# Spectral heat diffusion through an adjacency matrix, residual added, then layer normalisation

A Trainium2 kernel in raw Bass, and a series of changes to it. Each change is traced through the code, then its result is given.

The kernel streams 512 by 512 blocks of `adj` as 64 groups of four 128-row tiles, even groups into `kept` and odd groups into `passing`. Every fp32 operand of the two matrix products is split into a high and a low part, and PE sums three products per tile: `first_product` builds the spectral rows in `y_ps`, and `second_product`, nine groups later, multiplies the transposed tile by the scaled spectrum into `o_ps`. Even groups are transposed by PE from `kept`, odd groups by VectorE from the reloaded `again`; ScalarE makes the high parts, and VectorE and GpSimd make the low parts. VectorE adds each group's `o_ps` to `acc`, which starts as the transposed `x`, and the tail transposes the rows back and normalises them. Each engine runs its own instruction stream, with three trips of a 16-group loop between unrolled ends, and counted semaphores order every hand-over.

## The reference

~~~python
import numpy as np
import jax
import jax.numpy as jnp
def _softmax(x, axis=-1):
    return jax.nn.softmax(x, axis=axis)
def _gelu(x):
    return jax.nn.gelu(x, approximate=True)
def _silu(x):
    return jax.nn.silu(x)
def _sigmoid(x):
    return jax.nn.sigmoid(x)
def _layernorm(x, axis=-1, eps=1e-05):
    m = jnp.mean(x, axis=axis, keepdims=True)
    v = jnp.var(x, axis=axis, keepdims=True)
    return (x - m) / jnp.sqrt(v + eps)
def _scatter_add(tgt, idx, src, axis=0):
    return tgt.at[idx].add(src)
def _segment_sum(src, seg, n):
    return jax.ops.segment_sum(src, seg, n)
kernel_name = 'mk_adj_resnorm_d1_adj_r2_a5696c'
def setup_inputs(seed: int=0):
    np.random.seed(seed)
    _w = jnp.asarray
    def _rec_inputs():
        import jax
        import jax.numpy as jnp
        _gk = jax.random.key(seed)
        x = -0.0005207 + 1.001 * jax.random.normal(jax.random.fold_in(_gk, 1), (4096, 128), jnp.float32)
        _a = jax.random.bernoulli(jax.random.fold_in(_gk, 2), 0.000488281, (4096, 4096))
        _a = jnp.logical_or(_a, jnp.swapaxes(_a, -1, -2))
        _a = jnp.logical_or(_a, jnp.eye(4096, dtype=bool))
        _af = _a.astype(jnp.float32)
        _af = _af * jax.random.uniform(jax.random.fold_in(_gk, 3), (4096, 4096), jnp.float32, 0.05, 5.41998)
        adj = _af
        return (x, adj)
    x, adj = _rec_inputs()
    def _L0_gnn_setup():
        import jax, jax.numpy as jnp
        import numpy as np
        N = 4096
        C = 128
        key = jax.random.key(seed)
        k1, k2, k3 = jax.random.split(key, 3)
        x = jax.random.normal(k1, (N, C), dtype=jnp.float32)
        evals = jax.random.uniform(k2, (N,), dtype=jnp.float32)
        evecs = jax.random.normal(k3, (N, N), dtype=jnp.float32)
        t = jnp.ones((1,), dtype=jnp.float32)
        return {'x': x, 'evals': evals, 'evecs': evecs, 't': t}
    _L0_gnn_all = _L0_gnn_setup()
    _L0_gnn_in = {k: v for k, v in _L0_gnn_all.items() if k in ('evals', 't')}
    del _L0_gnn_all
    return {'x': x, 'adj': adj, 'L0_gnn_evals': _L0_gnn_in['evals'], 'L0_gnn_t': _L0_gnn_in['t']}
def reference(x, adj, L0_gnn_evals, L0_gnn_t):
    import jax
    import jax.numpy as jnp
    def _L0_gnn_ref(x, evals, evecs, t):
        import jax, jax.numpy as jnp
        import numpy as np
        N = 4096
        C = 128
        t_eff = jnp.clip(t[0], 1e-08, None)
        x_spec = jnp.einsum('nk,nc->kc', evecs, x)
        coefs = jnp.exp(-evals * t_eff)[:, None]
        out = jnp.einsum('nk,kc->nc', evecs, coefs * x_spec)
        return out
    x = _layernorm(x + _L0_gnn_ref(x, L0_gnn_evals, adj, L0_gnn_t), axis=-1)
    return x
_drawn_inputs = setup_inputs
def setup_inputs(seed=0):
    import zlib
    import numpy as np
    out = dict(_drawn_inputs(seed))
    spreads = {}
    factors = {}
    for name, (base, spread) in spreads.items():
        noise = np.random.default_rng([zlib.crc32(name.encode()), seed]).standard_normal(out[name].shape)
        drawn = base * np.exp(spread * noise) if base else spread * noise
        out[name] = jnp.asarray(drawn.astype(out[name].dtype))
    for name, factor in factors.items():
        out[name] = (out[name] * factor).astype(out[name].dtype)
    return out
~~~

## The kernel

This version passes the check below.

~~~python
from contextlib import ExitStack
import concourse.bass as bass
from concourse import mybir
F32 = mybir.dt.float32
F32R = mybir.dt.float32r
ALU = mybir.AluOpType
ACT = mybir.ActivationFunctionType
P = 128
Q = 32
W = 512
U = W // P
BUFFERS = 4
KEPT = 8
PASSING = 2
TURN = 16
EPS = 1e-5
T_MIN = 1e-8
def heat_layernorm(nc: bass.Bass, x: bass.AP, adj: bass.AP, evals: bass.AP, t: bass.AP, out: bass.AP):
    N, C = x.shape
    G = N // W
    B = N // W
    GROUPS = B * G
    TILES = GROUPS * U
    LAG = G + 1
    KT = N // P
    TURNS = (GROUPS - LAG) // TURN
    TT = TURN * U
    LEAD = LAG * U
    TAIL = TILES - LEAD
    assert C == P and N % W == 0 and TURN == 2 * G == 2 * KEPT and B % 2 == 0 and LAG % 2 == 1
    def rows(a, g):
        if g % 2 == 0:
            return a.rearrange("(g p u) c -> g p u c", p=P, u=U)[g]
        return a.rearrange("(g u p) c -> g p u c", p=P, u=U)[g]
    adj_by_quadrant = adj.rearrange("(g m r) k -> g r m k", r=Q, m=W // Q)
    with ExitStack() as ctx:
        def sb(name, shape, dt=F32):
            return ctx.enter_context(nc.sbuf_tensor(name, shape, dt))
        def sem(name):
            return ctx.enter_context(nc.semaphore(name))
        kept = sb("kept", [P, KEPT, U, W])
        passing = sb("passing", [P, PASSING, U, W])
        again = sb("again", [P, PASSING, W // Q, P])
        turned = sb("turned", [P, U, W])
        x_hi = sb("x_hi", [P, G, U, C], F32R)
        x_lo = sb("x_lo", [P, G, U, C], F32R)
        acc = sb("acc", [P, G, W])
        a_hi = sb("a_hi", [P, BUFFERS, W], F32R)
        a_lo = sb("a_lo", [P, BUFFERS, W], F32R)
        at_hi = sb("at_hi", [P, BUFFERS, W], F32R)
        at_lo = sb("at_lo", [P, BUFFERS, W], F32R)
        y_sb = sb("y_sb", [P, 2, W])
        s_hi = sb("s_hi", [P, 2, 2, U, C], F32R)
        s_lo = sb("s_lo", [P, 2, 2, U, C], F32R)
        ident = sb("ident", [P, P])
        evals_sb = sb("evals_sb", [KT, 2, P])
        t_sb = sb("t_sb", [KT, 1])
        neg_t = sb("neg_t", [KT, 1])
        coef_rows = sb("coef_rows", [KT, 2, P])
        coef = sb("coef", [P, 2, KT])
        eps_sb = sb("eps_sb", [P, 1])
        stats = sb("stats", [P, U, 6])
        mean_var = sb("mean_var", [P, 2, U, 2])
        std = sb("std", [P, 2, U])
        rstd = sb("rstd", [P, 2, U])
        shift = sb("shift", [P, 2, U])
        y_ps = ctx.enter_context(nc.psum_tensor("y_ps", [P, 2, W], F32))
        o_ps = ctx.enter_context(nc.psum_tensor("o_ps", [P, 2, W], F32))
        at_ps = ctx.enter_context(nc.psum_tensor("at_ps", [P, U, W], F32))
        x_loaded = [sem(f"x_loaded{g}") for g in range(G)]
        kept_loaded = [sem(f"kept_loaded{k}") for k in range(KEPT)]
        passing_loaded = [sem(f"passing_loaded{k}") for k in range(PASSING)]
        again_loaded = [sem(f"again_loaded{k}") for k in range(PASSING)]
        spectrum_loaded = sem("spectrum_loaded")
        out_stored = sem("out_stored")
        ident_zeroed = sem("ident_zeroed")
        ident_ready = sem("ident_ready")
        t_ready = sem("t_ready")
        eps_ready = sem("eps_ready")
        coef_rows_ready = sem("coef_rows_ready")
        coef_transposed = sem("coef_transposed")
        coef_ready = sem("coef_ready")
        x_hi_ready = sem("x_hi_ready")
        x_lo_ready = sem("x_lo_ready")
        x_transposed = sem("x_transposed")
        a_hi_ready = sem("a_hi_ready")
        a_lo_ready_dve = sem("a_lo_ready_dve")
        a_lo_ready_pool = sem("a_lo_ready_pool")
        first_done = sem("first_done")
        at_transposed = sem("at_transposed")
        at_turned = sem("at_turned")
        at_hi_ready = sem("at_hi_ready")
        at_lo_ready_dve = sem("at_lo_ready_dve")
        at_lo_ready_pool = sem("at_lo_ready_pool")
        second_done = sem("second_done")
        acc_written = sem("acc_written")
        y_copied = sem("y_copied")
        y_transposed = sem("y_transposed")
        s_scaled = sem("s_scaled")
        s_hi_ready = sem("s_hi_ready")
        s_ready = sem("s_ready")
        rows_transposed = sem("rows_transposed")
        stats_ready = sem("stats_ready")
        mean_var_ready = sem("mean_var_ready")
        std_ready = sem("std_ready")
        rstd_ready = sem("rstd_ready")
        shift_ready = sem("shift_ready")
        rows_ready = sem("rows_ready")
        def adj_tile(n):
            i = n // U
            return kept[:, i // 2 % KEPT, n % U] if i % 2 == 0 else passing[:, i // 2 % PASSING, n % U]
        def own(m):
            return m // U // 2 * U + m % U + 1
        def odd(m):
            return m // U % 2 == 1
        def on_pool(m):
            return m >= TAIL and odd(m)
        def pool_count(m):
            return sum(on_pool(k) for k in range(TAIL, m + 1))
        def at_tile(m):
            return turned[:, m % U] if on_pool(m) else at_ps[:, m % U]
        def at_hi_tile(m):
            return (a_hi if m >= TAIL and (m - TAIL) // BUFFERS % 2 == 0 else at_hi)[:, m % BUFFERS]
        def at_lo_tile(m):
            return (a_lo if m >= TAIL and (m - TAIL) // BUFFERS % 2 == 0 else at_lo)[:, m % BUFFERS]
        def finished(i):
            return i - LAG - 1 - (GROUPS - G)
        def s_made(i):
            return [(i // G - 1, i % G)] if i % G < 2 and G <= i <= GROUPS + 1 else []
        out_rows = [kept[:, 0:2].rearrange("p k u w -> p (k u) w")[:, g] for g in range(G)]
        block = ctx.enter_context(nc.Block())
        @block.sync
        def _(sp):
            def load_kept(i, turn=0):
                sp.dma_start(kept[:, i // 2 % KEPT], rows(adj, i % G)[:, :, bass.ts(turn * 2 + i // G, W)]
                             ).then_inc(kept_loaded[i // 2 % KEPT], 16)
            def load_passing(i, turn=0):
                sp.dma_start(passing[:, i // 2 % PASSING], rows(adj, i % G)[:, :, bass.ts(turn * 2 + i // G, W)]
                             ).then_inc(passing_loaded[i // 2 % PASSING], 16)
            def load_again(j, turn=0):
                for b in range(U):
                    columns = bass.ds(turn * (2 * W) + (j // G * W + b * P), P)
                    sp.dma_start(again[b * Q:(b + 1) * Q, j // 2 % PASSING], adj_by_quadrant[j % G, :, :, columns]
                                 ).then_inc(again_loaded[j // 2 % PASSING], 16)
            def step(i, turn=0):
                j = i - LAG
                if i % 2 == 1:
                    if 0 <= j and i + 7 < GROUPS:
                        sp.wait_ge(at_transposed, turn * (TT // 2) + own(j * U + U - 1))
                        load_kept(i + 7, turn)
                    if i + 4 < GROUPS:
                        sp.wait_ge(first_done, turn * TT + (i + 1) * U)
                        load_passing(i + 4, turn)
                elif 0 <= j and j + 4 < GROUPS:
                    sp.wait_ge(at_turned, turn * (TT // 2) + own(j * U + U - 1))
                    load_again(j + 4, turn)
            for i in range(LAG + 6):
                if i < G:
                    sp.dma_start(acc[:, i].rearrange("p (u c) -> p u c", u=U), rows(x, i)).then_inc(x_loaded[i], 16)
                if i % 2 == 0:
                    load_kept(i)
                elif i < 4:
                    load_passing(i)
                elif i <= LAG + 2:
                    step(i - 4)
                if i == LAG + 1:
                    load_again(1)
                if i == LAG + 3:
                    load_again(3)
            with sp.Fori(0, TURNS) as turn:
                for i in range(LAG, LAG + TURN):
                    step(i, turn)
            for i in range(LAG + TURNS * TURN, GROUPS + LAG):
                step(i)
            for g in range(G):
                sp.wait_ge(rows_ready, U * (g + 1))
                sp.dma_start(rows(out, g), out_rows[g].rearrange("p (u c) -> p u c", u=U)).then_inc(out_stored, 16)
            sp.wait_ge(out_stored, 16 * G)
        @block.gpsimd
        def _(pool):
            pool.memset(ident[:], 0.0).then_inc(ident_zeroed, 1)
            pool.wait_ge(ident_zeroed, 1)
            pool.affine_select(out=ident[:], in_=ident[:], compare_op=ALU.not_equal, fill=1.0, base=0,
                               pattern=[[-1, P]], channel_multiplier=1).then_inc(ident_ready, 1)
            pool.dma_start(evals_sb[:, 0], evals.rearrange("(k p) -> k p", p=P)).then_inc(spectrum_loaded, 16)
            for b in range(B):
                pool.dma_start(evals_sb[b * U:(b + 1) * U, 1].rearrange("k (b c) -> k b c", c=Q),
                              evals[b * W:(b + 1) * W].rearrange("(b k c) -> k b c", k=U, c=Q)
                              ).then_inc(spectrum_loaded, 16)
            pool.dma_start(t_sb[:], t.rearrange("(a b) -> a b", a=1).to_broadcast([KT, 1])).then_inc(spectrum_loaded, 16)
            def split_low(n, turn=0):
                pool.wait_ge(a_hi_ready, turn * TT + (n + 1))
                pool.tensor_tensor(a_lo[:, n % BUFFERS], adj_tile(n), a_hi[:, n % BUFFERS].bitcast(F32),
                                   ALU.subtract).then_inc(a_lo_ready_pool, 1)
            with pool.Fori(0, TURNS) as turn:
                for n in range(LEAD, LEAD + TT):
                    split_low(n, turn)
            for n in range(LEAD + TURNS * TT, TILES):
                split_low(n)
            for m in range(TAIL, TILES):
                if on_pool(m):
                    pool.wait_ge(at_hi_ready, m + 1)
                    pool.tensor_tensor(at_lo_tile(m), turned[:, m % U], at_hi_tile(m).bitcast(F32),
                                       ALU.subtract).then_inc(at_lo_ready_pool, 1)
        @block.scalar
        def _(act):
            def split_high(n, turn=0):
                i = n // U
                if n % U == 0 and i % 2 == 0:
                    act.wait_ge(kept_loaded[i // 2 % KEPT], turn * 16 + 16 * (i // 2 // KEPT + 1))
                if n % U == 0 and i % 2 == 1:
                    act.wait_ge(passing_loaded[i // 2 % PASSING],
                                turn * (16 * TURN // 2 // PASSING) + 16 * (i // 2 // PASSING + 1))
                if n >= BUFFERS:
                    act.wait_ge(first_done, turn * TT + (n + 1 - BUFFERS))
                act.activation(a_hi[:, n % BUFFERS], adj_tile(n), ACT.Copy).then_inc(a_hi_ready, 1)
            def split_high_transposed(m, turn=0):
                if odd(m):
                    act.wait_ge(at_turned, turn * (TT // 2) + own(m))
                    act.wait_ge(second_done, turn * TT + (m + 1 - (2 * BUFFERS if m >= TAIL else BUFFERS)))
                else:
                    act.wait_ge(at_transposed, turn * (TT // 2) + own(m))
                if TAIL <= m < TAIL + BUFFERS:
                    act.wait_ge(first_done, m + 1 - TAIL + TILES - BUFFERS)
                act.activation(at_hi_tile(m), at_tile(m), ACT.Copy).then_inc(at_hi_ready, 1)
            def copy_y(b, turn=0):
                act.wait_ge(first_done, turn * TT + G * U * (b + 1))
                if b >= 1:
                    act.wait_ge(s_ready, turn * 4 + 2 * b)
                act.activation(y_sb[:, 0], y_ps[:, b % 2], ACT.Copy).then_inc(y_copied, 1)
                act.activation(y_sb[:, 1].rearrange("p (k b c) -> p k b c", k=U, c=Q),
                               y_ps[:, b % 2].rearrange("p (b k c) -> p k b c", k=U, c=Q), ACT.Copy).then_inc(y_copied, 1)
            def split_s_high(b, order, turn=0):
                act.wait_ge(s_scaled, turn * 4 + (2 * b + order + 1))
                if b >= 2:
                    act.wait_ge(second_done, turn * TT + G * U * (b - 1))
                act.activation(s_hi[:, b % 2, order], y_sb[:, order].rearrange("p (u c) -> p u c", u=U), ACT.Copy).then_inc(s_hi_ready, 1)
            def deviation(g):
                act.wait_ge(mean_var_ready, g + 1)
                if g >= 2:
                    act.wait_ge(rstd_ready, g - 1)
                act.activation(std[:, g % 2], mean_var[:, g % 2, :, 1], ACT.Sqrt, bias=eps_sb[:]).then_inc(std_ready, 1)
            def normalise(g, u):
                act.wait_ge(shift_ready, g + 1)
                act.activation(out_rows[g][:, u * C:(u + 1) * C], y_ps[:, g % 2, u * C:(u + 1) * C], ACT.Identity,
                               scale=rstd[:, g % 2, u:u + 1], bias=shift[:, g % 2, u:u + 1]).then_inc(rows_ready, 1)
            def step(i, turn=0):
                j = i - LAG
                for u in range(U):
                    if i < GROUPS:
                        split_high(i * U + u, turn)
                    for b, order in s_made(i):
                        if order == 0 and u == 2:
                            copy_y(b, turn)
                    if j >= 0:
                        split_high_transposed(j * U + u, turn)
                    for b, order in s_made(i - 1):
                        if u == 1:
                            split_s_high(b, order, turn)
                    if u == 1 and finished(i) >= 1:
                        deviation(finished(i) - 1)
                    if u == 3 and finished(i) >= 1:
                        normalise(finished(i) - 1, 0)
                    if u < 3 and finished(i) >= 2:
                        normalise(finished(i) - 2, u + 1)
            for g in range(G):
                act.wait_ge(x_loaded[g], 16)
                act.activation(x_hi[:, g], acc[:, g].rearrange("p (u c) -> p u c", u=U), ACT.Copy).then_inc(x_hi_ready, 1)
                step(g)
                act.wait_ge(x_transposed, g + 1)
                act.wait_ge(x_lo_ready, g + 1)
                act.activation(acc[:, g], at_ps[:, g % U], ACT.Copy).then_inc(acc_written, 1)
            act.wait_ge(spectrum_loaded, 16 * (B + 2))
            act.wait_ge(t_ready, 1)
            act.activation(coef_rows[:], evals_sb[:], ACT.Exp, scale=neg_t[:]).then_inc(coef_rows_ready, 1)
            step(G)
            with act.Fori(0, TURNS) as turn:
                for i in range(LAG, LAG + TURN):
                    step(i, turn)
            act.wait_ge(eps_ready, 1)
            for i in range(LAG + TURNS * TURN, GROUPS + LAG):
                step(i)
            for u in range(1, U):
                normalise(G - 3, u)
            for g in (G - 2, G - 1):
                deviation(g)
                for u in range(U):
                    normalise(g, u)
        @block.vector
        def _(dve):
            dve.memset(eps_sb[:], EPS).then_inc(eps_ready, 1)
            def split_low(n):
                dve.wait_ge(a_hi_ready, n + 1)
                dve.tensor_tensor(a_lo[:, n % BUFFERS], adj_tile(n), a_hi[:, n % BUFFERS].bitcast(F32),
                                  ALU.subtract).then_inc(a_lo_ready_dve, 1)
            def turn_tile(m, turn=0):
                j = m // U
                if m % U == 0:
                    dve.wait_ge(again_loaded[j // 2 % PASSING],
                                turn * (16 * U * TURN // 2 // PASSING) + 16 * U * (j // 2 // PASSING + 1))
                if not on_pool(m):
                    dve.wait_ge(at_lo_ready_dve, turn * TT + (m - U + 1 - pool_count(m - U)))
                k = m % U
                dve.transpose(at_tile(m).rearrange("p (m r) -> p m r", r=Q),
                              again[:, j // 2 % PASSING, :, k * Q:(k + 1) * Q]).then_inc(at_turned, 1)
            def split_low_transposed(m, turn=0):
                dve.wait_ge(at_hi_ready, turn * TT + (m + 1))
                dve.tensor_tensor(at_lo_tile(m), at_tile(m),
                                  at_hi_tile(m).bitcast(F32), ALU.subtract).then_inc(at_lo_ready_dve, 1)
            def accumulate(j, turn=0):
                dve.wait_ge(second_done, turn * TT + U * (j + 1))
                dve.tensor_tensor(acc[:, j % G], o_ps[:, j % 2], acc[:, j % G], ALU.add).then_inc(acc_written, 1)
            def scale_s(b, order, turn=0):
                dve.wait_ge(y_transposed, turn * 4 + (2 * b + order + 1))
                c = coef[:, order, bass.ds(turn * (2 * U) + b * U, U)].unsqueeze(2).to_broadcast([P, U, C])
                dve.tensor_tensor(y_sb[:, order].rearrange("p (u c) -> p u c", u=U),
                                  y_ps[:, b % 2].rearrange("p (u c) -> p u c", u=U), c, ALU.mult).then_inc(s_scaled, 1)
            def split_s_low(b, order, turn=0):
                dve.wait_ge(s_hi_ready, turn * 4 + (2 * b + order + 1))
                dve.tensor_tensor(s_lo[:, b % 2, order], y_sb[:, order].rearrange("p (u c) -> p u c", u=U),
                                  s_hi[:, b % 2, order].bitcast(F32), ALU.subtract).then_inc(s_ready, 1)
            def statistics(g):
                dve.wait_ge(rows_transposed, g + 1)
                for u in range(U):
                    dve.bn_stats(stats[:, u], y_ps[:, g % 2, u * C:(u + 1) * C]).then_inc(stats_ready, 1)
                dve.wait_ge(stats_ready, U * (g + 1))
                if g >= 2:
                    dve.wait_ge(std_ready, g - 1)
                for u in range(U):
                    last = dve.bn_aggr(mean_var[:, g % 2, u], stats[:, u])
                last.then_inc(mean_var_ready, 1)
            def shift_and_scale(g):
                dve.wait_ge(std_ready, g + 1)
                if g >= 2:
                    dve.wait_ge(rows_ready, U * (g - 1))
                dve.reciprocal(rstd[:, g % 2], std[:, g % 2]).then_inc(rstd_ready, 1)
                dve.wait_ge(rstd_ready, g + 1)
                dve.scalar_tensor_tensor(shift[:, g % 2], mean_var[:, g % 2, :, 0], -1.0, rstd[:, g % 2],
                                         ALU.mult, ALU.mult).then_inc(shift_ready, 1)
            def tile_step(i, u, turn=0):
                j = i - LAG
                m = j * U + u
                for b, order in s_made(i):
                    if u == 3:
                        scale_s(b, order, turn)
                for b, order in s_made(i - 1):
                    if u == 0:
                        split_s_low(b, order, turn)
                if u == 0 and finished(i) >= 1:
                    shift_and_scale(finished(i) - 1)
                if u == 3 and finished(i) >= 0:
                    statistics(finished(i))
                if j >= 0 and m + 2 < TILES and not on_pool(m + 2):
                    split_low_transposed(m + 2, turn)
                if j >= 0 and m + 4 < TILES and odd(m + 4):
                    turn_tile(m + 4, turn)
            def step(i, turn=0):
                for u in range(1, U):
                    tile_step(i, u, turn)
                tile_step(i + 1, 0, turn)
                if i >= LAG:
                    accumulate(i - LAG, turn)
            for g in range(G):
                dve.wait_ge(x_hi_ready, g + 1)
                dve.tensor_tensor(x_lo[:, g], acc[:, g].rearrange("p (u c) -> p u c", u=U),
                                  x_hi[:, g].bitcast(F32), ALU.subtract).then_inc(x_lo_ready, 1)
                for n in range(g * U, (g + 1) * U):
                    split_low(n)
            dve.wait_ge(spectrum_loaded, 16 * (B + 2))
            dve.tensor_scalar(neg_t[:], t_sb[:], T_MIN, -1.0, ALU.max, ALU.mult).then_inc(t_ready, 1)
            for n in range(G * U, LEAD):
                split_low(n)
            dve.wait_ge(coef_transposed, 1)
            dve.tensor_copy(coef[:].rearrange("p o k -> p (o k)"), o_ps[:, 0, 0:2 * KT]).then_inc(coef_ready, 1)
            dve.wait_ge(coef_ready, 1)
            for u in range(U):
                tile_step(G, u)
            split_low_transposed(0)
            split_low_transposed(1)
            tile_step(LAG, 0)
            with dve.Fori(0, TURNS) as turn:
                for i in range(LAG, LAG + TURN):
                    step(i, turn)
            for i in range(LAG + TURNS * TURN, GROUPS + LAG):
                step(i)
            statistics(G - 1)
            shift_and_scale(G - 1)
        @block.tensor
        def _(pe):
            pe.wait_ge(ident_ready, 1)
            def transpose_tiles(m):
                for u in range(U):
                    last = pe.transpose(at_ps[:, m % U, u * P:(u + 1) * P],
                                        kept[:, m // U // 2 % KEPT, u, m % U * P:(m % U + 1) * P], ident[:])
                last.then_inc(at_transposed, 1)
            def first_product(n, turn=0):
                i, y = n // U, y_ps[:, n // U // G % 2]
                g, u = i % G, n % U
                first, end = g == 0 and u == 0, g == G - 1 and u == U - 1
                hi, lo = a_hi[:, n % BUFFERS], a_lo[:, n % BUFFERS]
                pe.wait_ge(a_hi_ready, turn * TT + (n + 1))
                if first and i // G >= 2:
                    pe.wait_ge(s_scaled, turn * 4 + 2 * (i // G - 1))
                pe.matmul(y, x_hi[:, g, u], hi, start=first, stop=False)
                pe.matmul(y, x_lo[:, g, u], hi, start=False, stop=False)
                if n < LEAD:
                    pe.wait_ge(a_lo_ready_dve, n + 1)
                else:
                    pe.wait_ge(a_lo_ready_pool, turn * TT + (n + 1 - LEAD))
                pe.matmul(y, x_hi[:, g, u], lo, start=False, stop=end).then_inc(first_done, 1)
            def second_product(m, turn=0):
                j, k, o = m // U, m % U, o_ps[:, m // U % 2]
                s_h, s_l = s_hi[:, j // G % 2, j % 2, k], s_lo[:, j // G % 2, j % 2, k]
                hi, lo = at_hi_tile(m), at_lo_tile(m)
                if k == 0:
                    if j % G < 2:
                        pe.wait_ge(s_ready, turn * 4 + (2 * (j // G) + j % G + 1))
                    pe.wait_ge(acc_written, turn * TURN + (G + j - 1))
                pe.wait_ge(at_hi_ready, turn * TT + (m + 1))
                pe.matmul(o, s_h, hi, start=k == 0, stop=False)
                pe.matmul(o, s_l, hi, start=False, stop=False)
                if on_pool(m):
                    pe.wait_ge(at_lo_ready_pool, pool_count(m))
                elif m >= TAIL:
                    pe.wait_ge(at_lo_ready_dve, m + 1 - pool_count(m))
                else:
                    pe.wait_ge(at_lo_ready_dve, turn * TT + (m + 1))
                pe.matmul(o, s_h, lo, start=False, stop=k == U - 1).then_inc(second_done, 1)
            def transpose_y(b, order, turn=0):
                pe.wait_ge(y_copied, turn * 4 + 2 * (b + 1))
                if order == 1:
                    pe.wait_ge(s_scaled, turn * 4 + (2 * b + 1))
                for k in range(U):
                    last = pe.transpose(y_ps[:, b % 2, k * C:(k + 1) * C], y_sb[:, order, k * P:(k + 1) * P], ident[:])
                last.then_inc(y_transposed, 1)
            def transpose_rows(g):
                pe.wait_ge(acc_written, GROUPS + g + 1)
                if g >= 2:
                    pe.wait_ge(rows_ready, U * (g - 1))
                for u in range(U):
                    last = pe.transpose(y_ps[:, g % 2, u * C:(u + 1) * C], acc[:, g, u * P:(u + 1) * P], ident[:])
                last.then_inc(rows_transposed, 1)
            def step(i, turn=0):
                j = i - LAG
                for u in range(U):
                    m = j * U + u
                    if j >= 0 and m + 3 < TILES and not odd(m + 3):
                        transpose_tiles(m + 3)
                    if i < GROUPS:
                        first_product(i * U + u, turn)
                    for b, order in s_made(i):
                        if u == 1:
                            transpose_y(b, order, turn)
                    if j >= 0:
                        second_product(m, turn)
                    if u == 1 and finished(i) >= 0:
                        transpose_rows(finished(i))
            for g in range(G):
                pe.wait_ge(x_loaded[g], 16)
                if g >= U:
                    pe.wait_ge(acc_written, g - U + 1)
                for u in range(U):
                    last = pe.transpose(at_ps[:, g % U, u * P:(u + 1) * P], acc[:, g, u * C:(u + 1) * C], ident[:])
                last.then_inc(x_transposed, 1)
                pe.wait_ge(x_lo_ready, g + 1)
                step(g)
            pe.wait_ge(coef_rows_ready, 1)
            for order in range(2):
                last = pe.transpose(o_ps[:, 0, order * KT:(order + 1) * KT], coef_rows[:, order],
                                    ident[0:KT, 0:KT])
            last.then_inc(coef_transposed, 1)
            step(G)
            pe.wait_ge(acc_written, G)
            for m in range(3):
                transpose_tiles(m)
            with pe.Fori(0, TURNS) as turn:
                for i in range(LAG, LAG + TURN):
                    step(i, turn)
            for i in range(LAG + TURNS * TURN, GROUPS + LAG):
                step(i)
            transpose_rows(G - 1)
def kernel(x, adj, L0_gnn_evals, L0_gnn_t):
    import numpy as np
    from concourse import bacc
    from concourse.bass_utils import run_bass_kernel_spmd
    nc = bacc.Bacc("TRN2", target_bir_lowering=False, num_devices=1)
    given = {"x": x, "adj": adj, "evals": L0_gnn_evals, "t": L0_gnn_t}
    arrays = {name: np.ascontiguousarray(a) for name, a in given.items()}
    ins = [nc.dram_tensor(name, a.shape, mybir.dt.from_np(a.dtype), kind="ExternalInput").ap()
           for name, a in arrays.items()]
    out = nc.dram_tensor("out", arrays["x"].shape, F32, kind="ExternalOutput").ap()
    heat_layernorm(nc, *ins, out)
    return run_bass_kernel_spmd(nc, [arrays], core_ids=[0]).results[0]["out"]
~~~

## The check

Each version is built for the chip and then run in the instruction-level simulator with its race detector on. The run must end, and the outputs must be finite and agree with the reference within bounds. A version can fail by a data race (a PSUM bank conflict among them), a semaphore race, a deadlock, NaN or inf, wrong values, a read of memory that it has not written, or a refusal by the build. The simulator fills memory that was never written with NaN and refuses most reads of bytes that still belong to an earlier tile.

## Change 1, to the kernel above

~~~diff
--- before.py
+++ after.py
@@ -114,15 +114,11 @@
         def odd(m):
             return m // U % 2 == 1
         def on_pool(m):
-            return m >= TAIL and odd(m)
+            return m >= TAIL and odd(m) and False
         def pool_count(m):
             return sum(on_pool(k) for k in range(TAIL, m + 1))
         def at_tile(m):
             return turned[:, m % U] if on_pool(m) else at_ps[:, m % U]
-        def at_hi_tile(m):
-            return (a_hi if m >= TAIL and (m - TAIL) // BUFFERS % 2 == 0 else at_hi)[:, m % BUFFERS]
-        def at_lo_tile(m):
-            return (a_lo if m >= TAIL and (m - TAIL) // BUFFERS % 2 == 0 else at_lo)[:, m % BUFFERS]
         def finished(i):
             return i - LAG - 1 - (GROUPS - G)
         def s_made(i):
@@ -182,12 +178,6 @@
             pool.wait_ge(ident_zeroed, 1)
             pool.affine_select(out=ident[:], in_=ident[:], compare_op=ALU.not_equal, fill=1.0, base=0,
                                pattern=[[-1, P]], channel_multiplier=1).then_inc(ident_ready, 1)
-            pool.dma_start(evals_sb[:, 0], evals.rearrange("(k p) -> k p", p=P)).then_inc(spectrum_loaded, 16)
-            for b in range(B):
-                pool.dma_start(evals_sb[b * U:(b + 1) * U, 1].rearrange("k (b c) -> k b c", c=Q),
-                              evals[b * W:(b + 1) * W].rearrange("(b k c) -> k b c", k=U, c=Q)
-                              ).then_inc(spectrum_loaded, 16)
-            pool.dma_start(t_sb[:], t.rearrange("(a b) -> a b", a=1).to_broadcast([KT, 1])).then_inc(spectrum_loaded, 16)
             def split_low(n, turn=0):
                 pool.wait_ge(a_hi_ready, turn * TT + (n + 1))
                 pool.tensor_tensor(a_lo[:, n % BUFFERS], adj_tile(n), a_hi[:, n % BUFFERS].bitcast(F32),
@@ -200,10 +190,17 @@
             for m in range(TAIL, TILES):
                 if on_pool(m):
                     pool.wait_ge(at_hi_ready, m + 1)
-                    pool.tensor_tensor(at_lo_tile(m), turned[:, m % U], at_hi_tile(m).bitcast(F32),
+                    pool.tensor_tensor(at_lo[:, m % BUFFERS], turned[:, m % U], at_hi[:, m % BUFFERS].bitcast(F32),
                                        ALU.subtract).then_inc(at_lo_ready_pool, 1)
         @block.scalar
         def _(act):
+            def load_spectrum():
+                act.dma_start(evals_sb[:, 0], evals.rearrange("(k p) -> k p", p=P)).then_inc(spectrum_loaded, 16)
+                for b in range(B):
+                    act.dma_start(evals_sb[b * U:(b + 1) * U, 1].rearrange("k (b c) -> k b c", c=Q),
+                                  evals[b * W:(b + 1) * W].rearrange("(b k c) -> k b c", k=U, c=Q)
+                                  ).then_inc(spectrum_loaded, 16)
+                act.dma_start(t_sb[:], t.rearrange("(a b) -> a b", a=1).to_broadcast([KT, 1])).then_inc(spectrum_loaded, 16)
             def split_high(n, turn=0):
                 i = n // U
                 if n % U == 0 and i % 2 == 0:
@@ -217,12 +214,10 @@
             def split_high_transposed(m, turn=0):
                 if odd(m):
                     act.wait_ge(at_turned, turn * (TT // 2) + own(m))
-                    act.wait_ge(second_done, turn * TT + (m + 1 - (2 * BUFFERS if m >= TAIL else BUFFERS)))
+                    act.wait_ge(second_done, turn * TT + (m + 1 - BUFFERS))
                 else:
                     act.wait_ge(at_transposed, turn * (TT // 2) + own(m))
-                if TAIL <= m < TAIL + BUFFERS:
-                    act.wait_ge(first_done, m + 1 - TAIL + TILES - BUFFERS)
-                act.activation(at_hi_tile(m), at_tile(m), ACT.Copy).then_inc(at_hi_ready, 1)
+                act.activation(at_hi[:, m % BUFFERS], at_tile(m), ACT.Copy).then_inc(at_hi_ready, 1)
             def copy_y(b, turn=0):
                 act.wait_ge(first_done, turn * TT + G * U * (b + 1))
                 if b >= 1:
@@ -267,6 +262,8 @@
                 act.wait_ge(x_loaded[g], 16)
                 act.activation(x_hi[:, g], acc[:, g].rearrange("p (u c) -> p u c", u=U), ACT.Copy).then_inc(x_hi_ready, 1)
                 step(g)
+                if g == 1:
+                    load_spectrum()
                 act.wait_ge(x_transposed, g + 1)
                 act.wait_ge(x_lo_ready, g + 1)
                 act.activation(acc[:, g], at_ps[:, g % U], ACT.Copy).then_inc(acc_written, 1)
@@ -299,14 +296,14 @@
                     dve.wait_ge(again_loaded[j // 2 % PASSING],
                                 turn * (16 * U * TURN // 2 // PASSING) + 16 * U * (j // 2 // PASSING + 1))
                 if not on_pool(m):
-                    dve.wait_ge(at_lo_ready_dve, turn * TT + (m - U + 1 - pool_count(m - U)))
+                    dve.wait_ge(at_lo_ready_dve, turn * TT + (m - U + 1))
                 k = m % U
                 dve.transpose(at_tile(m).rearrange("p (m r) -> p m r", r=Q),
                               again[:, j // 2 % PASSING, :, k * Q:(k + 1) * Q]).then_inc(at_turned, 1)
             def split_low_transposed(m, turn=0):
                 dve.wait_ge(at_hi_ready, turn * TT + (m + 1))
-                dve.tensor_tensor(at_lo_tile(m), at_tile(m),
-                                  at_hi_tile(m).bitcast(F32), ALU.subtract).then_inc(at_lo_ready_dve, 1)
+                dve.tensor_tensor(at_lo[:, m % BUFFERS], at_tile(m),
+                                  at_hi[:, m % BUFFERS].bitcast(F32), ALU.subtract).then_inc(at_lo_ready_dve, 1)
             def accumulate(j, turn=0):
                 dve.wait_ge(second_done, turn * TT + U * (j + 1))
                 dve.tensor_tensor(acc[:, j % G], o_ps[:, j % 2], acc[:, j % G], ALU.add).then_inc(acc_written, 1)
@@ -411,7 +408,7 @@
             def second_product(m, turn=0):
                 j, k, o = m // U, m % U, o_ps[:, m // U % 2]
                 s_h, s_l = s_hi[:, j // G % 2, j % 2, k], s_lo[:, j // G % 2, j % 2, k]
-                hi, lo = at_hi_tile(m), at_lo_tile(m)
+                hi, lo = at_hi[:, m % BUFFERS], at_lo[:, m % BUFFERS]
                 if k == 0:
                     if j % G < 2:
                         pe.wait_ge(s_ready, turn * 4 + (2 * (j // G) + j % G + 1))
~~~

The change computes every transposed low part on VectorE through single `at_hi` and `at_lo` rings and an always-false `on_pool`, and issues the spectrum loads from ScalarE after `step(1)`. Two things are to be checked: whether each tail write to `at_hi`, `at_lo` and `at_ps` follows the last read of the slot's previous tile, and whether `spectrum_loaded` reaches `16 * (B + 2)` before `evals_sb` and `t_sb` are read.

With `on_pool` always false, PE's `transpose_tiles` (even groups) and VectorE's `turn_tile` (odd groups) share the slots `at_ps[:, m % U]`. `second_product(m)` waits for `at_hi_ready` and `at_lo_ready_dve` at m + 1, so its end covers every read of tile m. An odd tile's `at_hi` write waits for `second_done` at m - 3, which covers tile m - 4. An even tile's waits for `at_transposed`, raised by transposes that PE issues after `second_product(m - 4)`; the TensorE page of the Trainium skill states that matmuls complete in program order. `at_lo` is written behind `at_hi_ready` at m + 1, and `turn_tile(m)` waits for `at_lo_ready_dve` at m - 3, so every slot is free when rewritten.

`load_spectrum` issues 1 + 8 + 1 transfers of 16 counts: 160, which is `16 * (B + 2)`. ScalarE issues them at `g == 1`, ahead of its own wait, and nothing before that point needs the spectrum. VectorE waits for 160 only after its eight `g` rounds, so both readers find the data landed.

Verdict: it passes the check.

Result: the version passed the check.

## Change 2, to the kernel above

~~~diff
--- before.py
+++ after.py
@@ -41,7 +41,6 @@
         kept = sb("kept", [P, KEPT, U, W])
         passing = sb("passing", [P, PASSING, U, W])
         again = sb("again", [P, PASSING, W // Q, P])
-        turned = sb("turned", [P, U, W])
         x_hi = sb("x_hi", [P, G, U, C], F32R)
         x_lo = sb("x_lo", [P, G, U, C], F32R)
         acc = sb("acc", [P, G, W])
@@ -109,6 +108,14 @@
         def adj_tile(n):
             i = n // U
             return kept[:, i // 2 % KEPT, n % U] if i % 2 == 0 else passing[:, i // 2 % PASSING, n % U]
+        def hi_order(j):
+            if j * U <= TAIL:
+                return [[j * U + u] for u in range(U)]
+            return [[j * U + u, (j + 1) * U + u] if j % 2 == 0 else [] for u in range(U)]
+        def hi_count(m):
+            if m < TAIL + U:
+                return m + 1
+            return m // (2 * U) * (2 * U) + 2 * (m % U) + 1 + odd(m)
         def own(m):
             return m // U // 2 * U + m % U + 1
         def odd(m):
@@ -117,8 +124,10 @@
             return m >= TAIL and odd(m)
         def pool_count(m):
             return sum(on_pool(k) for k in range(TAIL, m + 1))
+        def turned_tile(m):
+            return passing[:, (m // U // 2 + 1) % PASSING, m % U]
         def at_tile(m):
-            return turned[:, m % U] if on_pool(m) else at_ps[:, m % U]
+            return turned_tile(m) if on_pool(m) else at_ps[:, m % U]
         def at_hi_tile(m):
             return (a_hi if m >= TAIL and (m - TAIL) // BUFFERS % 2 == 0 else at_hi)[:, m % BUFFERS]
         def at_lo_tile(m):
@@ -199,8 +208,8 @@
                 split_low(n)
             for m in range(TAIL, TILES):
                 if on_pool(m):
-                    pool.wait_ge(at_hi_ready, m + 1)
-                    pool.tensor_tensor(at_lo_tile(m), turned[:, m % U], at_hi_tile(m).bitcast(F32),
+                    pool.wait_ge(at_hi_ready, hi_count(m))
+                    pool.tensor_tensor(at_lo_tile(m), turned_tile(m), at_hi_tile(m).bitcast(F32),
                                        ALU.subtract).then_inc(at_lo_ready_pool, 1)
         @block.scalar
         def _(act):
@@ -253,7 +262,8 @@
                         if order == 0 and u == 2:
                             copy_y(b, turn)
                     if j >= 0:
-                        split_high_transposed(j * U + u, turn)
+                        for m in hi_order(j)[u]:
+                            split_high_transposed(m, turn)
                     for b, order in s_made(i - 1):
                         if u == 1:
                             split_s_high(b, order, turn)
@@ -299,12 +309,16 @@
                     dve.wait_ge(again_loaded[j // 2 % PASSING],
                                 turn * (16 * U * TURN // 2 // PASSING) + 16 * U * (j // 2 // PASSING + 1))
                 if not on_pool(m):
-                    dve.wait_ge(at_lo_ready_dve, turn * TT + (m - U + 1 - pool_count(m - U)))
+                    dve.wait_ge(at_lo_ready_dve, turn * TT + (m - U + 1))
+                elif m < TAIL + 4 * U:
+                    dve.wait_ge(first_done, TILES - (2 * U if m < TAIL + 2 * U else 0))
+                else:
+                    dve.wait_ge(at_lo_ready_pool, pool_count(m - 4 * U))
                 k = m % U
                 dve.transpose(at_tile(m).rearrange("p (m r) -> p m r", r=Q),
                               again[:, j // 2 % PASSING, :, k * Q:(k + 1) * Q]).then_inc(at_turned, 1)
             def split_low_transposed(m, turn=0):
-                dve.wait_ge(at_hi_ready, turn * TT + (m + 1))
+                dve.wait_ge(at_hi_ready, turn * TT + hi_count(m))
                 dve.tensor_tensor(at_lo_tile(m), at_tile(m),
                                   at_hi_tile(m).bitcast(F32), ALU.subtract).then_inc(at_lo_ready_dve, 1)
             def accumulate(j, turn=0):
@@ -352,8 +366,9 @@
                     statistics(finished(i))
                 if j >= 0 and m + 2 < TILES and not on_pool(m + 2):
                     split_low_transposed(m + 2, turn)
-                if j >= 0 and m + 4 < TILES and odd(m + 4):
-                    turn_tile(m + 4, turn)
+                ahead = 4 if m + 4 < TAIL + U else 7
+                if j >= 0 and m + ahead < TILES and odd(m + ahead):
+                    turn_tile(m + ahead, turn)
             def step(i, turn=0):
                 for u in range(1, U):
                     tile_step(i, u, turn)
@@ -416,7 +431,7 @@
                     if j % G < 2:
                         pe.wait_ge(s_ready, turn * 4 + (2 * (j // G) + j % G + 1))
                     pe.wait_ge(acc_written, turn * TURN + (G + j - 1))
-                pe.wait_ge(at_hi_ready, turn * TT + (m + 1))
+                pe.wait_ge(at_hi_ready, turn * TT + hi_count(m))
                 pe.matmul(o, s_h, hi, start=k == 0, stop=False)
                 pe.matmul(o, s_l, hi, start=False, stop=False)
                 if on_pool(m):
~~~

The change drops `turned`, puts tail transposes in `passing`, turns tiles further ahead, and interleaves ScalarE's tail high parts in pairs of groups. Two things are to be checked: whether every read of a `passing` slot's earlier contents is finished before `turn_tile` overwrites it, and whether `hi_count(m)` equals the position of tile `m` in the order in which `split_high_transposed` raises `at_hi_ready`.

Groups 55, 57, 59, 61 and 63 map through `turned_tile` to `passing` slots 0, 1, 0, 1, 0. The last `adj` groups there are 61 (tiles 244 to 247) in slot 0 and 63 (252 to 255) in slot 1. Group 55 waits for `first_done` at 248 and group 57 at 256; `first_product` itself waited for `a_hi_ready` and `a_lo_ready_pool`, so ScalarE and GpSimd have finished reading. From group 59 on, the wait is `pool_count(m - 4 * U)`, the tile that held the same slot; GpSimd's subtraction follows ScalarE's read through `at_hi_ready`. No overwrite comes early.

Through group 55 `hi_order` is plain and `hi_count` is m + 1. Then ScalarE issues 224, 228, 225, 229 and so on, at positions 225, 226, 227, 228; the formula gives 224 + 2u + 1, plus one for the odd group. Tile 228 + u is turned at VectorE's m = 221 + u, while `split_low_transposed(224 + u)` comes at 222 + u and needs turned tiles only through 227 + u. Every count is exact and can be reached.

Verdict: it passes the check.

Result: the version passed the check.

## Change 3, on top of change 1

~~~diff
--- before.py
+++ after.py
@@ -114,7 +114,7 @@
         def odd(m):
             return m // U % 2 == 1
         def on_pool(m):
-            return m >= TAIL and odd(m) and False
+            return m >= TAIL and odd(m)
         def pool_count(m):
             return sum(on_pool(k) for k in range(TAIL, m + 1))
         def at_tile(m):
@@ -215,9 +215,11 @@
                 if odd(m):
                     act.wait_ge(at_turned, turn * (TT // 2) + own(m))
                     act.wait_ge(second_done, turn * TT + (m + 1 - BUFFERS))
+                    source = turned[:, m % U]
                 else:
                     act.wait_ge(at_transposed, turn * (TT // 2) + own(m))
-                act.activation(at_hi[:, m % BUFFERS], at_tile(m), ACT.Copy).then_inc(at_hi_ready, 1)
+                    source = at_ps[:, m % U]
+                act.activation(at_hi[:, m % BUFFERS], source, ACT.Copy).then_inc(at_hi_ready, 1)
             def copy_y(b, turn=0):
                 act.wait_ge(first_done, turn * TT + G * U * (b + 1))
                 if b >= 1:
@@ -235,17 +237,18 @@
                 if g >= 2:
                     act.wait_ge(rstd_ready, g - 1)
                 act.activation(std[:, g % 2], mean_var[:, g % 2, :, 1], ACT.Sqrt, bias=eps_sb[:]).then_inc(std_ready, 1)
-            def normalise(g, u):
+            def normalise(g):
                 act.wait_ge(shift_ready, g + 1)
-                act.activation(out_rows[g][:, u * C:(u + 1) * C], y_ps[:, g % 2, u * C:(u + 1) * C], ACT.Identity,
-                               scale=rstd[:, g % 2, u:u + 1], bias=shift[:, g % 2, u:u + 1]).then_inc(rows_ready, 1)
+                for u in range(U):
+                    act.activation(out_rows[g][:, u * C:(u + 1) * C], y_ps[:, g % 2, u * C:(u + 1) * C], ACT.Identity,
+                                   scale=rstd[:, g % 2, u:u + 1], bias=shift[:, g % 2, u:u + 1]).then_inc(rows_ready, 1)
             def step(i, turn=0):
                 j = i - LAG
                 for u in range(U):
                     if i < GROUPS:
                         split_high(i * U + u, turn)
                     for b, order in s_made(i):
-                        if order == 0 and u == 2:
+                        if order == 0 and u == 1:
                             copy_y(b, turn)
                     if j >= 0:
                         split_high_transposed(j * U + u, turn)
@@ -255,9 +258,7 @@
                     if u == 1 and finished(i) >= 1:
                         deviation(finished(i) - 1)
                     if u == 3 and finished(i) >= 1:
-                        normalise(finished(i) - 1, 0)
-                    if u < 3 and finished(i) >= 2:
-                        normalise(finished(i) - 2, u + 1)
+                        normalise(finished(i) - 1)
             for g in range(G):
                 act.wait_ge(x_loaded[g], 16)
                 act.activation(x_hi[:, g], acc[:, g].rearrange("p (u c) -> p u c", u=U), ACT.Copy).then_inc(x_hi_ready, 1)
@@ -277,12 +278,10 @@
             act.wait_ge(eps_ready, 1)
             for i in range(LAG + TURNS * TURN, GROUPS + LAG):
                 step(i)
-            for u in range(1, U):
-                normalise(G - 3, u)
-            for g in (G - 2, G - 1):
-                deviation(g)
-                for u in range(U):
-                    normalise(g, u)
+            deviation(G - 2)
+            normalise(G - 2)
+            deviation(G - 1)
+            normalise(G - 1)
         @block.vector
         def _(dve):
             dve.memset(eps_sb[:], EPS).then_inc(eps_ready, 1)
~~~

The change restores the tail's GpSimd share, gives `split_high_transposed` an explicit `source`, moves `copy_y` to `u == 1`, and normalises a whole row group in one call. Two things are to be checked: whether the waits in `copy_y` and `normalise` can be met at their new places in ScalarE's order, and whether `source` names the buffer that `turn_tile` wrote for every odd-group tile.

`copy_y(b)` now stands at i = 8(b + 1), `u == 1`, and waits for `first_done` at 32(b + 1), products of groups whose high parts ScalarE has already issued. Its `s_ready` wait, 2b, belongs to the block before. For g up to 5, `normalise(g)` stands at `u == 3` of step g + 67 and needs `shift_ready` at g + 1; VectorE raises it after `deviation(g)`, which ScalarE issues at `u == 1` of that same step; the calls for `G - 2` and `G - 1` stand after the last step, each behind its own `deviation`. Both waits can be met.

`turn_tile(m)` writes `at_tile(m)`, which is `turned[:, m % U]` only where `on_pool(m)` holds, so from tile 220 on. For earlier odd groups it is `at_ps[:, m % U]`. The new `source = turned[:, m % U]` is taken for every `odd(m)`.

The first such tile is 4, in the loop's first trip. `turn_tile(4)` fills `at_ps[:, 0]` and raises `at_turned` to 1; `split_high_transposed(4)` passes that wait and `second_done` at 1, then copies `turned[:, 0]`. The only writer of `turned` first touches it at tile 220, so ScalarE reads memory never written. On a chip, stale bytes would enter `at_hi` and the products.

Verdict: it reads memory that it has not written, or goes out of bounds.

Result: the version read memory that it had not written, or went out of bounds.

~~~text
RuntimeError: Attempt to read data for sbuf tensor turned (id: 9) accessed memory that's uninitialized
~~~

## Change 4, on top of change 2

~~~diff
--- before.py
+++ after.py
@@ -381,23 +381,24 @@
                                   x_hi[:, g].bitcast(F32), ALU.subtract).then_inc(x_lo_ready, 1)
                 for n in range(g * U, (g + 1) * U):
                     split_low(n)
-            dve.wait_ge(spectrum_loaded, 16 * (B + 2))
-            dve.tensor_scalar(neg_t[:], t_sb[:], T_MIN, -1.0, ALU.max, ALU.mult).then_inc(t_ready, 1)
+                dve.wait_ge(x_transposed, g + 1)
+                dve.wait_ge(x_lo_ready, g + 1)
+                dve.tensor_copy(acc[:, g], at_ps[:, g % U]).then_inc(acc_written, 1)
+                if g == 0:
+                    dve.wait_ge(coef_transposed, 1)
+                    dve.tensor_copy(coef[:].rearrange("p o k -> p (o k)"), o_ps[:, 0, 0:2 * KT]).then_inc(coef_ready, 1)
             for n in range(G * U, LEAD):
                 split_low(n)
-            dve.wait_ge(coef_transposed, 1)
-            dve.tensor_copy(coef[:].rearrange("p o k -> p (o k)"), o_ps[:, 0, 0:2 * KT]).then_inc(coef_ready, 1)
             dve.wait_ge(coef_ready, 1)
-            for u in range(U):
-                tile_step(G, u)
+            step(G)
             split_low_transposed(0)
             split_low_transposed(1)
-            tile_step(LAG, 0)
             with dve.Fori(0, TURNS) as turn:
                 for i in range(LAG, LAG + TURN):
                     step(i, turn)
             for i in range(LAG + TURNS * TURN, GROUPS + LAG):
                 step(i)
+            shift_and_scale(G - 2)
             statistics(G - 1)
             shift_and_scale(G - 1)
         @block.tensor
~~~

The change adds `acc` copies and the `coef` copy to VectorE's first loop, removes its `neg_t` computation, and reshapes its `step` and `shift_and_scale` calls. Two things are to be checked: whether PE can raise `coef_transposed` while VectorE waits for it at `g == 0`, and whether `neg_t` is still written and `t_ready` still raised before ScalarE's `Exp`.

PE raises `coef_transposed` after its loop over eight `g`, and round 1 of that loop waits for `x_lo_ready` at 2. VectorE raises that count in its own round 1, behind `dve.wait_ge(coef_transposed, 1)` in round 0, so the circle closes. The deleted `tensor_scalar` was the only writer of `neg_t` and the only source of `t_ready`, so ScalarE could never pass `act.wait_ge(t_ready, 1)` to its `Exp`.

Both are deadlocks, but a third place in round 0 stands ahead of them. ScalarE still copies `at_ps[:, g % U]` into `acc[:, g]` after `x_transposed` and `x_lo_ready` at 1. The new `dve.tensor_copy(acc[:, g], at_ps[:, g % U])` waits for the same two counts. VectorE follows ScalarE only through `a_hi_ready` at 4, raised by `split_high(3)`; ScalarE's copy is its next activation.

Neither copy waits for the other, and both read `at_ps[:, 0]`. The PSUM page of the Trainium skill counts two engines reading one bank and quadrant as a collision. Neither copy needs `coef_transposed`, so the race is met before the engines stand still.

Verdict: it fails with a data race.

Result: the version failed with a data race.

~~~text
PsumBankConflict: PSUM bank conflict (core 0): DVE READ(at_ps) and the earlier Activation READ(at_ps) both use PSUM bank 4, partitions 0-31, and nothing orders them: the earlier instruction is Activation instruction #6 and engine DVE is only synchronized with Activation instructions through #5. Two engines may not access one 2048-byte PSUM bank within the same 32-partition quadrant at the same time, reads included and whether or not their bytes overlap (here partitions 0-127 on Activation and 0-127 on DVE): the bank is one single-ported RAM per partition and the hardware does not arbitrate. On trn2 the NEFF runs to completion and NRT reports TRAINIUM_NC_ERROR_TYPE_PSUM_COLLISION (NRT_EXEC_COMPLETED_WITH_ERR, code 1004), a colliding read can return corrupted data and a colliding Activation or DVE write is mostly dropped; measured for every pairing of a PE write, an Activation read or write and a DVE read or write in one block, clean across quadrants and across banks. Order the two with a semaphore wait, or put them on different banks. (neuron-cc's scheduler fences such pairs, in a pass concourse does not run; Tile serializes the accesses to each PSUM bank.)
[cut]
~~~
